# A change to a kernel

A Trainium2 kernel in raw Bass. Each change is traced through the code before it is run; then its result is given, and at the end why.

## The inputs

From the reference program:

~~~python
kernel_name = 'mk_vit_tower_d2_tok_img1024_r4_897436'
~~~

The reference program's inputs, by name, type and shape:

~~~text
x: float32 [32, 3, 96, 96]
L0_tok_W_lin: float32 [256, 768]
L0_tok_b_lin: float32 [256]
L0_tok_class_token: float32 [1, 1, 256]
L0_tok_position_embeddings: float32 [1, 37, 256]
L0_attn_cond_in_W: float32 [256, 128]
L0_attn_rot_theta: float32 [64]
L0_attn_cond_norm_w: float32 [128]
L0_attn_delta_W: float32 [128, 784]
L0_attn_qkv_ramp_logit: float32 [3, 256]
L0_attn_beta_ramp_logit: float32 [16]
L0_attn_ctrl_W: float32 [256, 1056]
L0_attn_ctrl_b: float32 [1056]
L0_attn_q_conv_w: float32 [256, 4]
L0_attn_k_conv_w: float32 [256, 4]
L0_attn_v_conv_w: float32 [256, 4]
L0_attn_out_norm_w: float32 [16]
L0_attn_out_proj_W: float32 [256, 256]
L0_attn_out_proj_b: float32 [256]
L0_ffn_w1: float32 [1024, 256]
L0_ffn_conv_w: float32 [1024, 1, 3]
L0_ffn_conv_b: float32 [1024]
L0_ffn_w2: float32 [256, 1024]
L1_attn_Wq: float32 [16, 16, 256]
L1_attn_bq: float32 [16, 16]
L1_attn_Wk: float32 [16, 16, 256]
L1_attn_bk: float32 [16, 16]
L1_attn_Wv: float32 [16, 16, 256]
L1_attn_bv: float32 [16, 16]
L1_ffn_gate_w: float32 [32, 256]
L1_ffn_gate_bias: float32 [32]
L1_ffn_w_gate: float32 [32, 128, 256]
L1_ffn_w_up: float32 [32, 128, 256]
L1_ffn_w_down: float32 [32, 256, 128]
L1_ffn_sh_gate: float32 [256, 256]
L1_ffn_sh_up: float32 [256, 256]
L1_ffn_sh_down: float32 [256, 256]
~~~

## The kernel

This version passes the check below. Parts that the changes do not touch are left out, as marked.

~~~python
from contextlib import ExitStack
import numpy as np
import concourse.bass as bass
from concourse import mybir
F32, F16, BF16 = mybir.dt.float32, mybir.dt.float16, mybir.dt.bfloat16
ALU = mybir.AluOpType
ACT = mybir.ActivationFunctionType
AX = mybir.AxisListType.X
B, S, D, H = 32, 37, 256, 16
DH = D // H
T = B * S
NP = S - 1
FK = 3 * 16 * 16 // 128
NCH = 4
BC = B // NCH
CH = BC * S
HG, HJ = 4, 4
# ... lines 18 to 20 left out
NE, NX = 32, 34
NT = (T + 127) // 128
TP = NT * 128
LAST = T - (NT - 1) * 128
BP = B // 2
HALF = T // 2
HT = (HALF + 127) // 128
LEAD = 4
MAGIC = 12582912.0
NEG = -1.0e30
WS = 256.0
AS = 16.0
# ... lines 33 to 40 left out
EVENTS = (
# ... lines 42 to 44 left out
    + ["consts", "ang", "trig", "ramp", "dw"]
    + ["wlinh", "wlinl", "xth", "xtl", "condh", "condl", "ctrlh", "ctrll", "dwh", "dwl", "wouth", "woutl", "wqkh",
       "wqkl", "gwh", "gwl"]
    + [f"ln{i}_{k}" for i in range(1, 5) for k in ("sq", "rec", "xh", "xl")]
    + ["states", "csq", "crec", "chh", "chl", "dbh", "dbl"]
    + ["conv", "post", "qksq", "qkrec", "kqh", "kql", "vh", "vl"]
    + ["decay", "km", "rload", "u", "bcopy", "ucopy", "later", "added", "prodq", "o", "qcol", "qadded", "ocopy", "oread",
       "osq", "oms", "ors", "on", "ogh", "ogl"]
    + ["wsum", "wq", "xabs", "am1", "mx1_tok", "xq", "fy", "fconv", "sil", "fabs", "am2", "mx2_tok", "scaled", "hq", "hqa", "wnorm", "wround", "mxpad", "taps"]
# ... lines 54 to 60 stand in the diff
    def add(key, who):
        count[who] += 1
        place[key] = (len(place), who, count[who])
    def norm(name, lead=None):
        for q in range(NCH + 1):
            if lead and q < NCH:
                lead(q)
            if q:
# ... lines 69 to 130 left out
GROUPS = [(t, min(t + 8, S)) for t in range(0, S, 8)]
# ... lines 132 to 173 left out
KK = 3 * DH
# ... lines 175 to 183 left out
def tower(nc, a, out, probe=None):
    place = plan_tiles()
    order = list(place)
    with ExitStack() as ctx:
        def sb(name, shape, dt=F32):
            return ctx.enter_context(nc.sbuf_tensor(name, shape, dt))
        def sem(name):
            return ctx.enter_context(nc.semaphore(name))
        ev = {name: sem(name) for name in EVENTS}
        own = {e: sem("own_" + e) for e in ("act", "dve", "pool")}
        filled = {"act": sem("filled_act"), "dve": sem("filled_dve"), "f2": sem("filled_f2")}
# ... lines 195 to 204 stand in the diff
            return banks[router_bank[key] if key in router_bank else place[key][0] % 8]
        def who(key):
            return place[key][1]
        def nth(key):
            return place[key][2]
        def full(eng, key):
            eng.wait_ge(filled[who(key)], nth(key))
        hT = sb("hT", [128, 2, T])
        xh = sb("xh", [128, 2, TP], F16)
        xl = sb("xl", [128, 2, TP], F16)
        ident = sb("ident", [128, 128])
        identh = sb("identh", [128, 128], F16)
        mean_ones = sb("mean_ones", [128, 128])
        spread = sb("spread", [128, 128])
# ... lines 219 to 237 left out
        def sm(name, i=0, rows=slice(0, 128)):
            return small[rows, SMALL[name][0] + i:SMALL[name][0] + i + 1]
        def after(eng, key):
            eng.wait_ge(emptied[who(key)], nth(key))
        def cols(q, n=CH):
            return slice(q * n, (q + 1) * n)
# ... lines 244 to 294 left out
        AB = carve(19100, HJ, 2, S, S)
        bvt = carve(12032, S, HJ, DH)
        ASB = carve(0, 2, S, 128, parts=74)
# ... lines 298 to 308 left out
        gate = carve(40744, 2, T)
# ... lines 310 to 350 left out
        W = carve(0, NX // 2, 2, 2, 3 * D, dt=F16)
        wraw = carve(39200, 2, 3 * D)
        cb_ = carve(27648, 2, HALF)
        sg = carve(29424, HALF)
        t1 = carve(30016, HALF)
        ah = carve(30608, 2, HALF, dt=F16)
        al = carve(31200, 2, HALF, dt=F16)
        LG = 34352
        scr = carve(LG, NT, NE)
        sc = carve(LG + 320, NT, NE)
        ps6 = carve(LG + 640, NT * 8, 6)
        gsc = carve(LG + 1120, NT, 8)
        cmp1 = carve(LG + 1200, NT, 8, 8)
        cmp2 = carve(LG + 1840, NT, 8, 8)
        rank = carve(LG + 2480, NT, 8)
        msk = carve(LG + 2560, NT, NE)
        top8 = carve(LG + 2880, NT, 8)
# ... lines 368 to 370 left out
        res = carve(LG, HT, D)
        cT = carve(38016, T, parts=32)
        gwr = carve(44060, 2, NE)
        gwh = carve(44124, 2, NE, dt=F16)
        gwl = carve(44156, 2, NE, dt=F16)
        gbias = carve(44188, NE)
        lower = carve(44220, 8, 8)
        PT_BANK, O_BANK = 4, 6
        def stack(eng, name, turns):
            for t in turns:
                c, h, p, i = TURNED[t]
                if turner(t) == name:
                    eng.wait_ge(ev["turned"], t + 1)
                    dst = (ks if i else qs)[:, 4 * c + p, 2 * CH * h:2 * CH * h + 2 * CH].rearrange("p (i t) -> p i t", i=2)
                    src = psum[0:64 + KK, turn_bank(t):turn_bank(t) + 2, 0:CH]
                    if name == "act":
                        eng.activation(dst, src, ACT.Copy).then_inc(ev["turned_act"], 1)
                    else:
                        eng.tensor_copy(dst, src).then_inc(ev["turned_dve"], 1)
# ... lines 390 to 396 left out
        def o_bank(k):
            return banks[O_BANK + k % 2][:, 0:16 * (DH + 1)].rearrange("p (x v) -> p x v", v=DH + 1)
        comb_dram = nc.dram_tensor("comb", [NE // 2, 2, 2, HALF], F32).ap()
        def added_by(s_, g):
            return sum(len(GROUPS) - 1 - x // 8 for x in range(s_)) + g - s_ // 8
        def row(s_, n=1):
            g = s_ // 8
            return bank(("R", g))[:, 64 * (s_ - 8 * g):64 * (s_ - 8 * g + n)]
        def column(eng, dst, kind, s_, t0, t1, u):
            w = t1 - t0
            a_ = AB[:, :, kind, t0:t1, s_].rearrange("p j t -> p t j").unsqueeze(3).to_broadcast([128, w, HJ, DH])
            u = u.unsqueeze(1).to_broadcast([128, w, HJ, DH])
            return eng.tensor_tensor(dst[:, 0:w * HJ * DH].rearrange("p (t j v) -> p t j v", j=HJ, v=DH), a_, u,
# ... lines 410 to 415 stand in the diff
        def moe_sp(sp):
            def weights(i, s_):
                sp.dma_start(wraw[:, s_], a["wmoe"][i, s_]).then_inc(ev[f"wraw{s_}"], 16)
            def combine(hf, i, s_):
                sp.dma_start(cb_[:, s_], comb_dram[i - 1, s_, hf:hf + 1].partition_broadcast(128)).then_inc(
                    ev[f"comb{s_}"], 16)
            for e in range(2, LEAD + 2):
                sp.wait_ge(ev["wlo"], e - 1)
                weights(e // 2, e % 2)
# ... lines 425 to 432 stand in the diff
            for hf in range(2):
                base = NX * hf
                if hf == 0:
                    with sp.Fori(1, (NX - LEAD - 2) // 2) as i:
                        for s_ in range(2):
                            sp.wait_ge(ev["t1"], i * 2 + (s_ + 1))
                            combine(hf, i + 1, s_)
                            sp.wait_ge(ev["wlo"], i * 2 + (s_ + LEAD + 1))
                            weights(i + (LEAD + 2) // 2, s_)
                    first = (NX - LEAD - 2) // 2
                else:
                    first = 1
                with sp.Fori(first, NX // 2 - 1) as i:
                    for s_ in range(2):
                        sp.wait_ge(ev["t1"], i * 2 + (base + s_ + 1))
                        combine(hf, i + 1, s_)
                if hf == 0:
                    for s_ in range(2):
                        sp.wait_ge(ev["t1"], NX - 1 + s_)
                        combine(1, 1, s_)
                sp.wait_ge(ev["res"], 3 * hf + 2)
                sp.dma_start(out_rows[hf * HALF:hf * HALF + 512].rearrange("(i p) d -> p i d", p=128),
                             res[:, 0:4]).then_inc(ev["stored"], 16)
                sp.wait_ge(ev["res"], 3 * hf + 3)
                sp.dma_start(out_rows[hf * HALF + 512:(hf + 1) * HALF], res[0:HALF - 512, 4]).then_inc(
                    ev["stored"], 16)
            sp.wait_ge(ev["stored"], 64)
        def weight_low(dve, i, s_, count):
            dve.wait_ge(ev["whi"], count)
            dve.scalar_tensor_tensor(W[:, i, s_, 1], wraw[:, s_], WS, W[:, i, s_, 0], ALU.mult, ALU.subtract).then_inc(
                ev["wlo"], 1)
        def weight_high(act, i, s_, count):
# ... lines 465 to 473 stand in the diff
                    act.wait_ge(ev["a"], e2 + s_)
                act.activation(sg.rearrange("p (c t) -> p c t", c=2), psum[:, GATE_UP:GATE_UP + 2, 0:CH], ACT.Silu,
                               scale=1.0 / WS).then_inc(ev["silu"], 1)
                if not first:
# ... lines 478 to 489 stand in the diff
                for n in range(3):
                    act.wait_ge(ev["outT"], 3 * hf + n + 1)
                    w, m = (2, 128) if n < 2 else (1, HALF - 512)
                    act.activation(res[0:m, 2 * n:2 * n + w], banks[ACC[n]][0:m, 0:w * D].rearrange(
# ... lines 494 to 508 stand in the diff
                    with act.Fori(1, first) as i:
                        for s_ in range(2):
                            turn(i * 2, s_, False, True)
                            weight_high(act, i + LEAD // 2, s_, i * 16 + 16 * (LEAD // 2 + 1))
                with act.Fori(first, NX // 2) as i:
                    for s_ in range(2):
                        turn(i * 2 + base, s_, False, True)
            rows_out(1)
        def moe_dve(dve, link):
            t1v = t1.rearrange("p (c t) -> p c t", c=2)
            up = psum[:, GATE_UP + 2:GATE_UP + 4, 0:CH]
            def gated(e2, s_):
                dve.wait_ge(ev["silu"], e2 + (s_ + 1))
                dve.wait_ge(ev["t1"], e2 + (s_ + 1))
                dve.tensor_tensor(t1, t1, sg, ALU.mult).then_inc(ev["a"], 1)
            def rest(e2, s_, first=False):
                if not first:
                    dve.wait_ge(ev["dn"], e2 + (s_ - 1))
                dve.wait_ge(ev["ah"], e2 + (s_ + 1))
                dve.tensor_tensor(al[:, s_], t1, ah[:, s_], ALU.subtract).then_inc(ev["al"], 1)
            def shared(hf, s_):
                e2 = NX * hf
                dve.wait_ge(ev["gu"], e2 + (s_ + 1))
                if hf or s_:
# ... lines 533 to 538 stand in the diff
            link(dve.tensor_tensor(ps6[:, :, 0:2], g4[:, :, 0:4:2], g4[:, :, 1:4:2], ALU.add))
            link(dve.tensor_tensor(ps6[:, :, 2:4], g4[:, :, 0:2], g4[:, :, 2:4], ALU.add))
# ... lines 541 to 555 stand in the diff
            for i in range(NT):
                link(dve.max(top8[:, i], msk[:, i]), hold=i == NT - 1)
# ... lines 558 to 565 stand in the diff
            link(dve.reciprocal(wtot[:, 1], wtot[:, 0]))
# ... lines 567 to 575 stand in the diff
                dve.wait_ge(ev["al"], e2 + s_)
                dve.tensor_tensor(t1v, up, cb_[:, s_].rearrange("p (c t) -> p c t", c=2), ALU.mult).then_inc(
                    ev["t1"], 1)
                gated(e2, s_)
                rest(e2, s_)
            for hf in range(2):
                base = NX * hf
                cbase = 16 * (NE // 2) * hf
                if hf:
                    for s_ in range(2):
                        shared(1, s_)
                        rest(base, s_)
                first = 1
                if hf == 0:
                    first = (NX - LEAD) // 2
                    with dve.Fori(1, first) as i:
                        for s_ in range(2):
                            turn(i * 2, s_, i * 16)
                            weight_low(dve, i + LEAD // 2, s_, i * 2 + (LEAD + s_ + 1))
                with dve.Fori(first, NX // 2) as i:
                    for s_ in range(2):
                        turn(i * 2 + base, s_, i * 16 + cbase)
                for x in range(4):
                    c, ch = x % 2, x // 2
                    if x == 0:
                        dve.wait_ge(ev["down0"], hf + 1)
                    elif x == 2:
                        dve.wait_ge(ev["dn"], NX * (hf + 1))
                    tokens = hT[:, c, hf * HALF + CH * ch:hf * HALF + CH * ch + CH]
# ... lines 605 to 623 stand in the diff
                        ins = pe.transpose(bk[0:32, 128 * (i % 4):128 * (i % 4) + w], wsel[0:w, i], ident[0:w, 0:w])
                    ins.then_inc(filled[who(("cT", n))], 1)
            def gate_up(hf, i, s_, e2, first):
                if hf == 0:
                    pe.wait_ge(ev["wlo"], e2 + (s_ + 1))
                if not first:
                    pe.wait_ge(ev["silu"], e2 + s_)
                    pe.wait_ge(ev["t1"], e2 + s_)
                for kind in range(2):
                    for ch in range(2):
                        cs = slice(hf * HALF + ch * CH, hf * HALF + (ch + 1) * CH)
                        for k in range(2):
                            ins = product(psum[:, GATE_UP + 2 * kind + ch, 0:CH], W[:, i, s_, 0, kind * D + 128 * k:kind * D + 128 * k + 128],
                                          W[:, i, s_, 1, kind * D + 128 * k:kind * D + 128 * k + 128], xh[:, k, cs], xl[:, k, cs], k == 0, k == 1)
                ins.then_inc(ev["gu"], 1)
            def down(i, s_, e2, start=False, stop=False, parts=range(4)):
                if 0 in parts:
                    pe.wait_ge(ev["al"], e2 + (s_ + 1))
                for x in parts:
                    c, ch = x % 2, x // 2
                    dst = psum[:, ACC[x], 0:CH]
                    high, low = (W[:, i, s_, kind, 2 * D + 128 * c:2 * D + 128 * c + 128] for kind in range(2))
                    pe.matmul(dst, high, ah[:, s_, cols(ch)], start=start, stop=False, skip_group_check=True)
                    pe.matmul(dst, high, al[:, s_, cols(ch)], start=False, stop=False, skip_group_check=True)
                    ins = pe.matmul(dst, low, ah[:, s_, cols(ch)], start=False, stop=stop, skip_group_check=True)
                    if stop and x == 1:
# ... lines 650 to 655 stand in the diff
                    for t, _, m in half_tiles(0)[2 * n:2 * n + 2]:
                        for c in range(2):
                            at = (t % 2) * D + 128 * c
                            ins = pe.transpose(banks[ACC[n]][0:m, at:at + 128],
                                               hT[:, c, hf * HALF + 128 * t:hf * HALF + 128 * t + m], ident[:])
# ... lines 661 to 679 stand in the diff
                    down(i, 0, i * 2 + base)
                down(NX // 2 - 1, 1, base + NX - 2, stop=True)
            rows_out(1)
        @block.sync
        def _(sp):
            def load(dst, src, name):
                sp.dma_start(dst, src).then_inc(ev[name], 16)
            load(small[:], a["small"], "l_small")
# ... lines 688 to 719 left out
            if probe:
                after(sp, PROBE[probe])
                sp.dma_start(out, hT[:]).then_inc(ev["stored"], 16)
                sp.wait_ge(ev["stored"], 16)
        @block.gpsimd
        def _(pool):
            chain = [0]
            def link(ins, hold=True):
                chain[0] += 1
                ins.then_inc(own["pool"], 1)
                if hold:
                    pool.wait_ge(own["pool"], chain[0])
            link(pool.memset(ident[:], 1.0))
            link(pool.affine_select(out=ident[:], in_=ident[:], pattern=[[-1, 128]], compare_op=ALU.is_equal, fill=0.0,
                                 base=0, channel_multiplier=1))
# ... lines 735 to 747 left out
            for q in range(4):
                v = heads[32 * q:32 * q + 32]
                link(pool.affine_select(out=v, in_=v, pattern=[[-8, 4], [-1, 8], [0, 16]], compare_op=ALU.is_equal, fill=0.0,
                                     base=0, channel_multiplier=1))
# ... lines 752 to 757 left out
            link(pool.affine_select(out=lower, in_=lower, pattern=[[-1, 8], [1, 8]], compare_op=ALU.is_ge, fill=1.0,
                                 base=0, channel_multiplier=0))
# ... lines 760 to 788 left out
            for s_ in range(S):
                pool.wait_ge(ev["ucopy"], s_ + 1)
                if s_ < QROWS:
# ... lines 792 to 794 left out
                    dst = prodq[:, s_ % 2, 0:HJ * DH * w].rearrange("p (j v s) -> p j v s", j=HJ, v=DH)
                    aq = AB[:, :, 1, s_, 0:w].unsqueeze(2).to_broadcast([128, HJ, DH, w])
                    pool.tensor_tensor(dst, aq, ut[:, :, :, 0:w], ALU.mult).then_inc(ev["prodq"], 1)
# ... lines 798 to 829 left out
        def _(act):
            chain = [0]
            def link(ins, hold=True):
                chain[0] += 1
                ins.then_inc(own["act"], 1)
                if hold:
                    act.wait_ge(own["act"], chain[0])
            def norm(name, split=True):
# ... lines 838 to 843 left out
                act.activation(sd, bank((name, "v"))[:, 0:CH], ACT.Sqrt, bias=eps[:, 0:1]).then_inc(emptied["act"], 1)
# ... lines 845 to 921 left out
            for j in range(HJ):
# ... lines 923 to 927 left out
                for c in range(2):
                    for n in range(len(ASPLIT)):
                        full(act, ("A", j, c, n))
                        b0, nb = ASTART[n], ASPLIT[n]
                        src = bank(("A", j, c, n))[0:74, 0:nb * 74].rearrange("p (b g s) -> p g s b", b=nb, g=2)
                        dst = ASB[:, j % 2].rearrange("p s (g b) -> p g s b", g=HG)[:, 2 * c:2 * c + 2, :, b0:b0 + nb]
# ... lines 934 to 962 left out
            for i, g in enumerate(QGROUPS):
                t0, t1 = GROUPS[g]
                act.wait_ge(ev["qadded"], t1)
                src = bank(("oq", g))[:, 0:64 * (t1 - t0)].rearrange("p (t j v) -> p t j v", j=HJ, v=DH)
# ... lines 967 to 1054 left out
        def _(dve):
            chain = [0]
            def link(ins, hold=True):
                chain[0] += 1
                ins.then_inc(own["dve"], 1)
                if hold:
                    dve.wait_ge(own["dve"], chain[0])
# ... lines 1062 to 1224 left out
            for j in range(HJ):
                if j + 1 < HJ:
                    mask_keys(j + 1, 1)
                for n_ in range(7):
# ... lines 1229 to 1233 left out
                    dst = AB[:, j, :, s0:S, s0:s0 + ns]
# ... lines 1235 to 1244 left out
            for s_ in range(S):
# ... lines 1246 to 1256 left out
                if inside:
# ... lines 1258 to 1262 left out
                    rest = row(s_ + 1, g1 - s_ - 1)
# ... lines 1264 to 1271 left out
                if s_ == WQ_AT - 2:
                    full(dve, ("ws",))
                    dve.tensor_scalar(wsum[:, 2:4], bank(("ws",))[:, 0:2], 1.0 / HID, 1e-5, ALU.mult, ALU.max).then_inc(emptied["dve"], 1)
                    after(dve, ("ws",))
                    dve.reciprocal(wsum[:, 0:2], wsum[:, 2:4]).then_inc(ev["wnorm"], 1)
            for i in range(2):
# ... lines 1278 to 1282 left out
                dve.tensor_reduce(oms[:, 0, tj].rearrange("p (t j) -> p t j", j=HJ), osq[:, ts], AX, ALU.add).then_inc(
                    ev["oms"], 1)
            for i in range(2):
# ... lines 1286 to 1291 left out
                dve.tensor_tensor(o[:, ts], o[:, ts], oms[:, 0, tj].rearrange("p (t j) -> p t j", j=HJ).unsqueeze(
                    3).to_broadcast([128, OPARTS[i + 1] - OPARTS[i], HJ, DH]), ALU.mult).then_inc(ev["on"], 1)
                dve.wait_ge(ev["on"], i + 1)
            for n_ in range(5):
# ... lines 1296 to 1299 left out
                dve.scalar_tensor_tensor(of, turned, sm("onw"), gf, ALU.mult, ALU.mult).then_inc(emptied["dve"], 1)
# ... lines 1301 to 1305 left out
            def op_evac(q):
                if q == 1:
                    dve.wait_ge(ev["wq"], 2)
                for c in range(2):
                    full(dve, ("op", c, q))
                    dve.scalar_tensor_tensor(hT[:, c, cols(q)], bank(("op", c, q))[:, 0:CH], sm("opb", c),
                                                     hT[:, c, cols(q)], ALU.add, ALU.add).then_inc(emptied["dve"], 1)
                    after(dve, ("op", c, q))
            def token_max(name):
                for n in range(3):
                    k, tail = min(4, NT - 4 * n), n == 2
                    full(dve, (name, "t", n))
                    bk = bank((name, "t", n)).rearrange("p (i f) -> p i f", f=128)
                    if tail:
                        link(dve.tensor_reduce(mxt[:, 0, 8:9], bk[:, 0:1], AX, ALU.max))
                        dve.tensor_reduce(mxt[0:LAST, 0, 9:10], bk[0:LAST, 1:2], AX, ALU.max).then_inc(emptied["dve"], 1)
                        after(dve, (name, "t", n))
                    else:
                        dve.tensor_reduce(mxt[:, 0, 4 * n:4 * n + 4], bk, AX, ALU.max).then_inc(emptied["dve"], 1)
# ... lines 1325 to 1335 left out
            for n in range(3):
# ... lines 1337 to 1339 left out
                dve.tensor_tensor(xc[:, :, x], xc[:, :, x], bank(("mx1", "r", n))[:, 0:w].unsqueeze(1).to_broadcast(
                    [128, 2, w]), ALU.mult).then_inc(emptied["dve"], 1)
# ... lines 1342 to 1348 left out
            for f in range(0, FC, 2):
                for x in (f, f + 1):
# ... lines 1351 to 1354 left out
                    for q in range(NCH):
                        full(dve, ("f1", x, q))
                        dve.scalar_tensor_tensor(fh[:, x % 2, cols(q)], bank(("f1", x, q))[:, 0:CH],
                                                 wsum[:, 2:3], mxb[:, cols(q)], ALU.mult, ALU.mult).then_inc(emptied["dve"], 1)
# ... lines 1359 to 1372 left out
            dve.wait_ge(ev["gwh"], 1)
            dve.tensor_tensor(gwl, gwr, gwh, ALU.subtract).then_inc(ev["gwl"], 1)
# ... lines 1375 to 1381 left out
            def f2_evac(q):
                for c in range(2):
# ... lines 1384 to 1386 left out
                    link(dve.scalar_tensor_tensor(ft[:, c, cols(q)], bank(("f2", c, q))[:, 0:CH], wsum[:, 3:4],
                                               mxb[:, cols(q)], ALU.mult, ALU.mult))
                    dve.tensor_tensor(hT[:, c, cols(q)], hT[:, c, cols(q)], ft[:, c, cols(q)], ALU.add).then_inc(emptied["f2"], 1)
            norm("ln3", lead=f2_evac)
            done = 0
            for c in range(2):
                for i, name, hi, lo in ((1, "bk", k1h, k1l), (0, "bq", q1h, q1l)):
                    for q in range(NCH):
                        done += 1
                        dve.wait_ge(ev["qk1h"], done)
                        dve.scalar_tensor_tensor(lo[:, c, cols(q)], bank(("qk1", i, c, q))[:, 0:CH], sm(name, c),
                                                 hi[:, c, cols(q)], ALU.add, ALU.subtract).then_inc(emptied["dve"], 1)
                if c == 0:
                    for n in range((VT + 1) // 2):
                        m, w = v_rows(n)
                        dve.wait_ge(ev["v1h"], n + 1)
                        dve.tensor_tensor(vt[0:m, 1, 2 * n:2 * n + w, :, 0:DH],
                                          bank(("v1", n))[0:m, 0:D * w].rearrange("p (i h v) -> p i h v", i=w, h=H),
                                          vt[0:m, 0, 2 * n:2 * n + w, :, 0:DH], ALU.subtract).then_inc(emptied["dve"], 1)
            stack(dve, "dve", range(FIRST_TURNS))
            for k in range(len(UNITS) + MIX_LAG):
                if k < len(UNITS):
                    dve.wait_ge(ev["att_s"], k + 1)
                    sc1 = s_banks(k)[0:101].rearrange("p i (h s) -> p i h s", s=S)
                    dve.tensor_reduce(pmax[0:101, k % 2].rearrange("p (i h) -> p i h", i=2), sc1, AX, ALU.max).then_inc(ev["att_max"], 1)
# ... lines 1412 to 1425 left out
                if x >= 0:
# ... lines 1427 to 1429 left out
                    dve.tensor_tensor(o1[0:101, 2 * n:2 * n + 2, 8 * c:8 * c + 8],
                                      o_bank(x)[0:101, :, 0:DH].rearrange("p (i h) v -> p i h v", i=2),
                                      orec[0:101, x % 2].rearrange("p (i h) -> p i h", i=2).unsqueeze(3).to_broadcast([101, 2, 8, DH]),
                                      ALU.mult).then_inc(ev["att_n"], 1)
                if k in LOW_AT:
                    e = LOW_AT.index(k)
                    weight_low(dve, e // 2, e % 2, e + 1)
            def turned_back(q):
# ... lines 1438 to 1453 stand in the diff
            norm("ln4", lead=turned_back, meanwhile=last_lows)
            moe_dve(dve, link)
        @block.tensor
        def _(pe):
            def fill(key):
                n = place[key][0]
                if key in moved:
                    after(pe, moved[key][1])
                elif n >= 8:
                    after(pe, order[n - 8])
                return bank(key)
            def product(dst, wh, wl, mh, ml, start, stop):
                pe.matmul(dst, wh, mh, start=start, stop=False)
                pe.matmul(dst, wh, ml, start=False, stop=False)
                return pe.matmul(dst, wl, mh, start=False, stop=stop)
            def norm(name, source, lead=None):
                for q in range(NCH + 1):
                    if lead and q < NCH:
                        lead(q)
                    if q:
# ... lines 1474 to 1477 left out
                        pe.matmul(ps, mean_ones[:], hT[:, 1, cols(x)], start=False, stop=True).then_inc(
                            filled[who((name, "m", x))], 1)
                bk = fill((name, "v"))
# ... lines 1481 to 1485 left out
                ins.then_inc(filled[who((name, "v"))], 1)
                pe.wait_ge(ev[name + "_rec"], 1)
                for q in range(NCH):
                    rows = slice(32 * q, 32 * q + 32)
                    pe.matmul(fill((name, "r", q))[:, 0:CH], spread[rows], sd[rows], start=True, stop=True).then_inc(filled[who((name, "r", q))], 1)
# ... lines 1491 to 1493 left out
            def tokens(q):
                pe.wait_ge(ev["xtl"], q + 1)
                for c in range(2):
# ... lines 1497 to 1501 left out
                    ins.then_inc(filled[who(("tok", c, q))], 1)
            norm("ln1", lambda q: ("tok", 1, q), tokens)
            pe.wait_ge(ev["condl"], 1)
            for i in range(2):
                for q in range(NCH):
# ... lines 1507 to 1511 left out
                    ins.then_inc(filled[who(("p", i, q))], 1)
            pe.wait_ge(ev["ctrll"], 1)
            for c in range(2):
                for q in range(NCH):
# ... lines 1516 to 1520 left out
                    ins.then_inc(filled[who(("g", c, q))], 1)
            pe.wait_ge(ev["csq"], 1)
            bk = fill(("cv",))
            for q in range(NCH):
                ins = pe.matmul(bk[32 * q:32 * q + 32, 0:CH], mean_ones[:, 0:32], r2[:, cols(q)], start=True, stop=True)
            ins.then_inc(filled[who(("cv",))], 1)
            pe.wait_ge(ev["crec"], 1)
            for q in range(NCH):
                rows = slice(32 * q, 32 * q + 32)
                pe.matmul(fill(("cr", q))[:, 0:CH], spread[rows], r3[rows, 0:CH], start=True, stop=True).then_inc(filled[who(("cr", q))], 1)
# ... lines 1531 to 1537 left out
            for q in range(NCH):
                w = slice(3 * D, 3 * D + 32)
                control(fill(("db", q))[0:32, 0:CH], w, w, q).then_inc(filled[who(("db", q))], 1)
            for m in range(6):
                for q in range(NCH):
                    w = slice(m * 128, (m + 1) * 128)
                    control(fill(("qkv", m, q))[:, 0:CH], w, w, q).then_inc(filled[who(("qkv", m, q))], 1)
                if m == 1:
                    pe.wait_ge(ev["dbl"], 1)
                    ps = fill(("dbT",))
                    for t in range(S):
                        for hg in range(HG):
                            dst = ps[32 * hg:32 * hg + 32, 8 * t:8 * t + 8]
# ... lines 1551 to 1553 left out
                    ins.then_inc(filled[who(("dbT",))], 1)
            bk = fill(("n2",))
# ... lines 1556 to 1560 left out
            ins.then_inc(filled[who(("n2",))], 1)
            pe.wait_ge(ev["qkrec"], 1)
            for m in range(4):
                for q in range(NCH):
                    rows = slice(32 * q, 32 * q + 32)
                    pe.matmul(fill(("n2r", m, q))[:, 0:CH], heads[rows, m].rearrange("p i r -> p (i r)"), nrm[rows],
                              start=True, stop=True).then_inc(filled[who(("n2r", m, q))], 1)
            pe.wait_ge(ev["vl"], 2)
            for n_ in range(5):
                ps = fill(("vT", n_))
                for t in range(8 * n_, min(8 * n_ + 8, S)):
                    for hg in range(HG):
                        dst = ps[32 * hg:32 * hg + 32, 64 * (t % 8):64 * (t % 8) + 64]
# ... lines 1574 to 1576 left out
                ins.then_inc(filled[who(("vT", n_))], 1)
            for key in AORDER:
# ... lines 1579 to 1594 left out
                ins.then_inc(filled[who(key)], 1)
# ... lines 1596 to 1636 left out
            def out_projection(q):
                for c in range(2):
# ... lines 1639 to 1644 left out
                    ins.then_inc(filled[who(("op", c, q))], 1)
            def token_max(name):
                for n in range(3):
                    if name == "mx1" and n < 2:
                        pe.wait_ge(ev["am1"], 2 * n + 2)
                    bk = fill((name, "t", n))
# ... lines 1651 to 1653 left out
                    ins.then_inc(filled[who((name, "t", n))], 1)
                for x, (kind, row) in enumerate((("r", 1), ("m", 3))):
                    pe.wait_ge(ev[name + "_tok"], x + 1)
                    for n in range(3):
                        bk = fill((name, kind, n))
# ... lines 1659 to 1663 left out
                        ins.then_inc(filled[who((name, kind, n))], 1)
# ... lines 1665 to 1690 left out
            for f in range(FC):
# ... lines 1692 to 1695 left out
                for q in range(NCH):
                    for c in range(2):
# ... lines 1698 to 1700 left out
                        if f == FC - 1:
                            ins.then_inc(filled[who(("f2", c, q))], 1)
            norm("ln3", lambda q: ("f2", 1, q))
            pe.wait_ge(ev["wqkl"], 1)
            for c in range(2):
                for i in (1, 0):
                    for q in range(NCH):
# ... lines 1708 to 1714 left out
                        ins.then_inc(filled[who(("qk1", i, c, q))], 1)
                if c == 0:
                    for n in range((VT + 1) // 2):
                        bk = fill(("v1", n))
# ... lines 1719 to 1724 left out
                        ins.then_inc(filled[who(("v1", n))], 1)
# ... lines 1726 to 1794 left out
                    turn_halves(t)
                if 0 <= k - TURN_LAG < len(UNITS):
                    turn_probs(k - TURN_LAG)
                if k >= MIX_LAG:
                    mix(k - MIX_LAG)
            pe.wait_ge(ev["att_n"], len(UNITS))
            def turn_back(q):
                for n in (2 * q, 2 * q + 1):
# ... lines 1803 to 1809 stand in the diff
            norm("ln4", lambda q: ("OT", 2 * q + 1), turn_back)
            moe_pe(pe, product)
def lay_out(i):
    f = {k: np.asarray(v) for k, v in i.items()}
    chunk = lambda w, k: np.ascontiguousarray(w.reshape(k, 128, -1).transpose(1, 0, 2))
    x = f["x"].reshape(B, 3, 6, 16, 6, 16).transpose(1, 3, 5, 0, 2, 4).reshape(3 * 256, B * NP)
    a = {"xt": chunk(x, FK), "wlin": chunk(f["L0_tok_W_lin"].T, FK)}
    ci = f["L0_attn_cond_in_W"]
# ... lines 1818 to 1829 left out
    gu = [np.concatenate([halves(f["L1_ffn_sh_" + n]), f["L1_ffn_w_" + n]]) for n in ("gate", "up")]
    gu = [w.transpose(0, 2, 1).reshape(NX, 2, 128, 128).transpose(0, 2, 1, 3).reshape(NX, 128, D) for w in gu]
    dn = np.concatenate([halves(f["L1_ffn_sh_down"].T).transpose(0, 2, 1), f["L1_ffn_w_down"]])
# ... lines 1833 to 1870 left out
~~~

## The check

Each version is built for the chip and then run in the instruction-level simulator with its race detector on. The run must end, and the outputs must be finite and agree with the reference within bounds. A version can fail by a data race, a semaphore race, a deadlock, NaN or inf, wrong values, a read of memory that it has not written, or a refusal by the build. The simulator fills memory that was never written with NaN and refuses most reads of bytes that still belong to an earlier tile. The race detector takes semaphore waits and drains, with what follows from them, as order. Queue order serves between TensorE's matmuls and transposes, except in the row-tile case below; on another engine it does not order a compute instruction's write after an earlier compute instruction's read, whatever the distance. It also counts as data races, when nothing orders them, two engines on one PSUM bank and 32-partition quadrant, reads included; two matmuls from different row tiles of one tiling mode into one bank and quadrant; and two Pool instructions in which different Q7 cores both read or both write the same 16 partitions, the cores being counted from each operand's start partition. A wait on an engine's compute instruction covers its earlier compute instructions. Most reads of SBUF or PSUM bytes last written under another tensor's name are refused, padding included.

## Change 1, to the kernel above

~~~diff
--- before.py
+++ after.py
@@ -54,7 +54,7 @@
     + ["pad1", "qk1h", "v1h", "v_one"]
     + ["v3", "turned", "turned_act", "turned_dve"]
     + ["att_s", "att_max", "att_e", "att_p", "att_hi", "att_lo", "att_t", "att_pa", "att_pb", "att_o", "att_n"]
-    + ["combine", "whi", "wlo", "gu", "silu", "t1", "a", "ah", "al", "dn", "down0", "summed", "outT", "res"]
+    + ["combine", "whi", "wlo", "gu", "silu", "t1", "a", "ah", "al", "dn", "down0", "summed", "spread", "spread_out", "outT", "res"]
 )
 def plan_tiles():
     place, count = {}, {"act": 0, "dve": 0, "f2": 0, "oq": 0}
@@ -195,10 +195,11 @@
         emptied = {"act": sem("emptied_act"), "dve": sem("emptied_dve"), "f2": sem("emptied_f2"), "row": ev["bcopy"], "oq": ev["oread"]}
         psum = ctx.enter_context(nc.psum_tensor("psum", [128, 8, 512], F32))
         banks = [psum[:, i] for i in range(8)]
-        router_bank = {("lg",): 7, **{("cT", n): 7 for n in range(3)}}
+        router_bank = {("lg",): 1, ("cT", 0): 7, ("cT", 1): 0, ("cT", 2): 1}
         n0 = place[("f2", 0, 0)][0]
         moved = {("f2", 0, 3): (n0 + 4, order[n0 - 4]), ("f2", 1, 3): (n0 + 7, order[n0 - 1]),
-                 ("ln3", "m", 0): (n0, ("f2", 0, 0)), ("ln3", "m", 1): (n0 + 1, ("f2", 1, 0))}
+                 ("ln3", "m", 0): (n0, ("f2", 0, 0)), ("ln3", "m", 1): (n0 + 1, ("f2", 1, 0)),
+                 ("ln4", "r", 2): (0, ("ln4", "v")), ("ln4", "r", 3): (7, ("ln4", "m", 3))}
         def bank(key):
             if key in moved:
                 return banks[moved[key][0] % 8]
@@ -410,6 +411,7 @@
                                      ALU.mult)
         block = ctx.enter_context(nc.Block())
         GATE_UP, ACC = 3, (0, 1, 2, 7)
+        SPREAD = (2, 7, 0, 1)
         out_rows = out.rearrange("b s d -> (b s) d")
         def half_tiles(hf):
             return [(i, hf * HALF + 128 * i, min(128, HALF - 128 * i)) for i in range(HT)]
@@ -425,8 +427,6 @@
             after(sp, ("cT", 2))
             sp.dma_start(comb_dram.rearrange("i s h t -> (i s) (h t)"), cT).then_inc(ev["comb_out"], 16)
             sp.wait_ge(ev["comb_out"], 16)
-            for s_ in range(2):
-                combine(0, 1, s_)
             for s_ in range(2):
                 sp.wait_ge(ev["wlo"], s_ + LEAD + 1)
                 weights((LEAD + 2) // 2, s_)
@@ -465,9 +465,6 @@
             act.wait_ge(ev[f"wraw{s_}"], count)
             act.activation(W[:, i, s_, 0], wraw[:, s_], ACT.Copy, scale=WS).then_inc(ev["whi"], 1)
         def moe_act(act, link):
-            full(act, ("lg",))
-            act.activation(scr, bank(("lg",))[:, 0:NT * NE].rearrange("p (i e) -> p i e", e=NE), ACT.Sigmoid).then_inc(emptied["act"], 1)
-            after(act, ("lg",))
             def turn(e2, s_, first, loop):
                 act.wait_ge(ev["gu"], e2 + (s_ + 1))
                 if not first or s_:
@@ -478,12 +475,46 @@
                     act.wait_ge(ev["dn"], e2 + (s_ - 1))
                 act.wait_ge(ev["a"], e2 + (s_ + 1))
                 act.activation(ah[:, s_], t1, ACT.Copy).then_inc(ev["ah"], 1)
-            def combine_rows():
-                for n in range(3):
-                    w = min(512, T - 512 * n)
-                    full(act, ("cT", n))
-                    act.activation(cT[:, 512 * n:512 * n + w], bank(("cT", n))[0:32, 0:w], ACT.Copy).then_inc(emptied["act"], 1)
-                    after(act, ("cT", n))
+            def combine_row(n):
+                w = min(512, T - 512 * n)
+                full(act, ("cT", n))
+                act.activation(cT[:, 512 * n:512 * n + w], bank(("cT", n))[0:32, 0:w], ACT.Copy).then_inc(emptied["act"], 1)
+            def first_combine(x):
+                s_, ch = x // 2, x % 2
+                act.wait_ge(ev["spread"], x + 1)
+                ins = act.activation(cb_[:, s_, cols(ch)], banks[SPREAD[x]][:, 0:CH], ACT.Copy)
+                if ch:
+                    ins.then_inc(ev[f"comb{s_}"], 16)
+                else:
+                    ins.then_inc(ev["spread_out"], 1)
+            def gate(e):
+                act.wait_ge(ev["gu"], e + 1)
+                if e:
+                    act.wait_ge(ev["a"], e)
+                act.activation(sg.rearrange("p (c t) -> p c t", c=2), psum[:, GATE_UP:GATE_UP + 2, 0:CH], ACT.Silu,
+                               scale=1.0 / WS).then_inc(ev["silu"], 1)
+            def high(e):
+                act.wait_ge(ev["a"], e + 1)
+                act.activation(ah[:, e], t1, ACT.Copy).then_inc(ev["ah"], 1)
+            def router():
+                gate(0)
+                full(act, ("lg",))
+                act.activation(scr, bank(("lg",))[:, 0:NT * NE].rearrange("p (i e) -> p i e", e=NE), ACT.Sigmoid).then_inc(emptied["act"], 1)
+                high(0)
+                gate(1)
+                act.wait_ge(ev["al"], 1)
+                act.activation(t1.rearrange("p (c t) -> p c t", c=2), psum[:, GATE_UP + 2:GATE_UP + 4, 0:CH], ACT.Copy,
+                               scale=AS / WS).then_inc(ev["t1"], 1)
+                for x in range(2):
+                    weight_high(act, LEAD // 2, x, 16 * (LEAD // 2 + 1))
+                combine_row(0)
+                high(1)
+                combine_row(1)
+                first_combine(0)
+                first_combine(1)
+                combine_row(2)
+                first_combine(2)
+                first_combine(3)
             def rows_out(hf):
                 if hf:
                     act.wait_ge(ev["stored"], 32)
@@ -494,15 +525,12 @@
                         "p (i d) -> p i d", d=D), ACT.Copy).then_inc(ev["res"], 1)
             for hf in range(2):
                 base = NX * hf
-                for s_ in range(2):
-                    turn(base, s_, hf == 0, False)
-                    if hf and s_ == 0:
-                        rows_out(0)
-                    if hf == 0 and s_ == 0:
-                        for x in range(2):
-                            weight_high(act, LEAD // 2, x, 16 * (LEAD // 2 + 1))
-                    elif hf == 0:
-                        combine_rows()
+                if hf:
+                    turn(base, 0, False, False)
+                    rows_out(0)
+                    turn(base, 1, False, False)
+                else:
+                    router()
                 first = 1
                 if hf == 0:
                     first = (NX - LEAD) // 2
@@ -533,6 +561,7 @@
                     dve.wait_ge(ev["al"], e2 + s_)
                 dve.tensor_scalar(t1v, up, AS / WS, None, ALU.mult).then_inc(ev["t1"], 1)
                 gated(e2, s_)
+            shared(0, 0)
             after(dve, ("lg",))
             link(dve.tensor_tensor(sc, scr, gbias.unsqueeze(1).to_broadcast([128, NT, NE]), ALU.add))
             g4 = sc.rearrange("p i (g e) -> p (i g) e", e=4)
@@ -541,15 +570,13 @@
             link(dve.tensor_tensor(ps6[:, :, 4:5], g4[:, :, 0:1], g4[:, :, 3:4], ALU.add))
             link(dve.tensor_tensor(ps6[:, :, 5:6], g4[:, :, 1:2], g4[:, :, 2:3], ALU.add))
             link(dve.tensor_reduce(gsc.rearrange("p i g -> p (i g)"), ps6, AX, ALU.max))
-            other = gsc.unsqueeze(2).to_broadcast([128, NT, 8, 8])
-            own = gsc.unsqueeze(3).to_broadcast([128, NT, 8, 8])
-            link(dve.tensor_tensor(cmp1, other, own, ALU.is_gt))
-            link(dve.tensor_tensor(cmp2, other, own, ALU.is_equal))
-            link(dve.tensor_tensor(cmp2, cmp2, lower.unsqueeze(1).to_broadcast([128, NT, 8, 8]), ALU.mult))
-            link(dve.tensor_tensor(cmp1, cmp1, cmp2, ALU.add))
-            link(dve.tensor_reduce(rank, cmp1, AX, ALU.add))
-            link(dve.tensor_scalar(rank, rank, 3.5, None, ALU.is_lt))
-            shared(0, 0)
+            for i in range(NT):
+                link(dve.max(rank[:, i], gsc[:, i]), hold=i == NT - 1)
+            link(dve.tensor_scalar(rank[:, :, 4:8], rank[:, :, 4:8], 0.0, NEG, ALU.mult, ALU.add))
+            rest(0, 0, True)
+            for i in range(NT):
+                link(dve.match_replace(top8[:, i], rank[:, i], gsc[:, i], -NEG), hold=i == NT - 1)
+            link(dve.tensor_scalar(rank, top8, -NEG, None, ALU.is_equal))
             link(dve.tensor_tensor(msk.rearrange("p i (g e) -> p i g e", e=4), sc.rearrange("p i (g e) -> p i g e", e=4),
                                 rank.unsqueeze(3).to_broadcast([128, NT, 8, 4]), ALU.mult))
             link(dve.tensor_scalar(msk, msk, 0.0, None, ALU.add))
@@ -558,8 +585,6 @@
             for i in range(NT):
                 link(dve.match_replace(repl[:, i], top8[:, i], msk[:, i], NEG), hold=i == NT - 1)
             link(dve.tensor_scalar(repl, repl, NEG, None, ALU.is_equal))
-            rest(0, 0, True)
-            shared(0, 1)
             link(dve.tensor_tensor(wsel, repl, scr, ALU.mult))
             link(dve.tensor_reduce(wtot[:, 0], wsel, AX, ALU.add))
             link(dve.tensor_scalar(wtot[:, 0], wtot[:, 0], 1e-20, None, ALU.add))
@@ -567,9 +592,10 @@
             link(dve.tensor_scalar(wtot[:, 1], wtot[:, 1], 2.5 * AS / WS, None, ALU.mult))
             dve.tensor_tensor(wsel, wsel, wtot[:, 1].unsqueeze(2).to_broadcast([128, NT, NE]), ALU.mult).then_inc(ev["combine"], 1)
             dve.wait_ge(ev["combine"], 1)
+            gated(0, 1)
+            weight_low(dve, LEAD // 2, 0, LEAD + 1)
             rest(0, 1, True)
-            for x in range(2):
-                weight_low(dve, LEAD // 2, x, LEAD + x + 1)
+            weight_low(dve, LEAD // 2, 1, LEAD + 2)
             def turn(e2, s_, count):
                 dve.wait_ge(ev["gu"], e2 + (s_ + 1))
                 dve.wait_ge(ev[f"comb{s_}"], count)
@@ -605,19 +631,21 @@
                     dve.scalar_tensor_tensor(tokens, psum[:, ACC[x], 0:CH], 1.0 / (AS * WS), tokens, ALU.mult,
                                              ALU.add).then_inc(ev["summed"], 1)
         def moe_pe(pe, product):
-            pe.wait_ge(ev["gwl"], 1)
-            pe.wait_ge(ev["ln4_xl"], NCH)
-            bk = bank(("lg",))
-            for i in range(NT):
-                for k in range(2):
-                    w = slice(128 * i, 128 * i + 128)
-                    ins = product(bk[:, NE * i:NE * i + NE], xh[:, k, w], xl[:, k, w], gwh[:, k], gwl[:, k], k == 0,
-                                  k == 1)
-            ins.then_inc(filled[who(("lg",))], 1)
+            def logits():
+                pe.wait_ge(ev["gwl"], 1)
+                bk = bank(("lg",))
+                for i in range(NT):
+                    pe.wait_ge(ev["ln4_xl"], (min(128 * i + 128, T) - 1) // CH + 1)
+                    for k in range(2):
+                        w = slice(128 * i, 128 * i + 128)
+                        ins = product(bk[:, NE * i:NE * i + NE], xh[:, k, w], xl[:, k, w], gwh[:, k], gwl[:, k], k == 0,
+                                      k == 1)
+                ins.then_inc(filled[who(("lg",))], 1)
             def combine_rows():
                 pe.wait_ge(ev["combine"], 1)
                 for n in range(3):
-                    after(pe, ("cT", n - 1) if n else ("lg",))
+                    if n == 0:
+                        after(pe, ("lg",))
                     bk = bank(("cT", n))
                     for i in range(4 * n, min(4 * n + 4, NT)):
                         w = min(128, T - 128 * i)
@@ -650,6 +678,14 @@
                         ins.then_inc(ev["down0"], 1)
                 if 3 in parts:
                     ins.then_inc(ev["dn"], 1)
+            def first_combine():
+                for x in range(4):
+                    s_, ch = x // 2, x % 2
+                    after(pe, ("cT", ch))
+                    if SPREAD[x] == 1:
+                        after(pe, ("cT", 2))
+                    pe.matmul(banks[SPREAD[x]][:, 0:CH], ident[0:32, s_:s_ + 1].to_broadcast([32, 128]),
+                              cT[:, cols(ch)], start=True, stop=True).then_inc(ev["spread"], 1)
             def rows_out(hf):
                 for n in range(3):
                     pe.wait_ge(ev["summed"], 4 * hf + (2, 4, 4)[n])
@@ -661,19 +697,28 @@
                     ins.then_inc(ev["outT"], 1)
             for hf in range(2):
                 base = NX * hf
-                gate_up(hf, 0, 0, base, hf == 0)
-                if hf:
+                if hf == 0:
+                    pe.wait_ge(ev["ln4_xl"], 2)
+                    gate_up(0, 0, 0, 0, True)
+                    logits()
+                    gate_up(0, 0, 1, 0, False)
+                    gate_up(0, 1, 0, 2, False)
+                    combine_rows()
+                    first_combine()
+                    pe.wait_ge(ev["spread_out"], 2)
+                    for s_ in range(2):
+                        pe.wait_ge(ev[f"comb{s_}"], 16)
+                    down(0, 0, 0, start=True)
+                    down(0, 1, 0)
+                    gate_up(0, 1, 1, 2, False)
+                    down(1, 0, 2)
+                else:
+                    gate_up(hf, 0, 0, base, False)
                     rows_out(0)
-                gate_up(hf, 0, 1, base, False)
-                if hf:
+                    gate_up(hf, 0, 1, base, False)
                     pe.wait_ge(ev["res"], 3)
                     down(0, 0, base, start=True)
-                else:
-                    down(0, 0, base, start=True, parts=range(3))
-                    combine_rows()
-                    after(pe, ("cT", 2))
-                    down(0, 0, base, start=True, parts=(3,))
-                with pe.Fori(1, NX // 2) as i:
+                with pe.Fori(1 if hf else 2, NX // 2) as i:
                     gate_up(hf, i, 0, i * 2 + base, False)
                     down(i - 1, 1, i * 2 + (base - 2))
                     gate_up(hf, i, 1, i * 2 + base, False)
@@ -1438,16 +1483,13 @@
                 for n in (2 * q, 2 * q + 1):
                     full(dve, ("OT", n))
                     for c in range(2):
-                        src = bank(("OT", n))[:, c * 202:c * 202 + 202].rearrange("p (b t) -> p b t", t=101)
-                        dst = hT[:, c, 4 * n * S:4 * (n + 1) * S].rearrange("p (b r t) -> p r b t", r=2, t=S)
-                        for r in range(2):
-                            ins = dve.scalar_tensor_tensor(dst[:, r], src[:, :, 64 * r:64 * r + S], sm("bv", c), dst[:, r],
-                                                       ALU.add, ALU.add)
-                            if c and r:
-                                ins.then_inc(emptied["dve"], 1)
-                                after(dve, ("OT", n))
-                            else:
-                                link(ins)
+                        src = bank(("OT", n))[:, 256 * c:256 * c + 256].rearrange("p (x u) -> p x u", u=64)[:, :, 0:S]
+                        dst = hT[:, c, 4 * n * S:4 * (n + 1) * S].rearrange("p (x t) -> p x t", t=S)
+                        ins = dve.scalar_tensor_tensor(dst, src, sm("bv", c), dst, ALU.add, ALU.add)
+                        if c:
+                            ins.then_inc(emptied["dve"], 1)
+                        else:
+                            link(ins, hold=False)
             def last_lows():
                 for e in range(len(LOW_AT), LEAD):
                     weight_low(dve, e // 2, e % 2, e + 1)
@@ -1803,7 +1845,7 @@
                     bk = fill(("OT", n))
                     for c in range(2):
                         for i in range(2):
-                            ins = pe.transpose(bk[:, 202 * c + 101 * i:202 * c + 101 * i + 101],
+                            ins = pe.transpose(bk[:, 256 * c + 128 * i:256 * c + 128 * i + 101],
                                                o1[0:101, 2 * n + i].rearrange("p h v -> p (h v)")[
                                                    :, 128 * c:128 * c + 128], ident[0:101, 0:101])
                     ins.then_inc(filled[who(("OT", n))], 1)
~~~

### Trace

1. Hunks in order.
 - EVENTS: adds "spread" and "spread_out".
 - router_bank: lg to bank 1, cT0/1/2 to banks 7/0/1. moved: ln4 r2 to bank 0 after ln4 v, ln4 r3 to bank 7 after ln4 m3.
 - SPREAD = (2, 7, 0, 1).
 - SP: the two first combine DMAs go.
 - ACT: moe_act gets `router()`, with gate, high, combine_row and first_combine; ACT also makes the second t1.
 - DVE: shared(0,0) first; group ranking by max/match_replace; shared(0,1) becomes gated(0,1).
 - PE: gate_up ahead of logits, spread matmuls, peeled trip, loop from 2.
 - turned_back and turn_back: OT stride 101 becomes 128, one DVE instruction per c, inner waits dropped.

2. Banks at the end of ln4. The plan adds OT and m keys through norm; some lines are left out. The order implied by the leads is OT0–3, m0, OT4, OT5, m1, OT6, OT7, m2, m3, v, r0–r3. With v in bank 0 and m3 in bank 7, as the moved entries imply, OT0 is bank 4, m1 is 3, OT6/OT7 are 4/5, m2 is 6, and r0/r1 are 1/2. Old r2/r3 would sit in 3/4, under gate_up; hence the moves. `fill` waits on v for r2 and on m3 for r3, so both overwrites follow the reads.

3. Does the early gate_up hit a live bank? It writes 3–6 after `pe.wait_ge(ev["ln4_xl"], 2)`. That needs r0 and r1, which need v, which needs all four chunks centred, so m1, m2, OT6 and OT7 are read. DVE may still read r3 in bank 7, which is another bank. The tokens used are 0..591, chunks 0 and 1 (CH 296): covered.

4. Logits in bank 1. r0 was read before xl 1. Tile i waits (min(128i+128,1184)-1)//296+1: i=0 gives 1, i=2 gives 2, i=4 gives 3, i=9 gives 4. Each tile's columns are ready; 320 columns fit the bank.

5. First two experts, by semaphore. PE gu=1. ACT gate(0): silu=1. DVE shared(0,0): t1=1, then a=1 after silu 1. PE gate_up(0,0,1) waits silu 1, t1 1: the readers of banks 3–6 are done. ACT sigmoid, then high(0) waits a 1: ah=1. DVE rest(0,0) waits ah 1: al=1. ACT gate(1) waits gu 2 and a 1, so sg has been read; silu=2. `act.wait_ge(ev["al"], 1)` precedes ACT's write of t1.

6. Is that t1 write after ACT's own read in high(0)? Queue order would not do. But al=1 was raised by DVE after it waited for ah≥1, the completion of that read, and DVE's own read raised al. Both are ordered. gated(0,1) waits silu 2 and t1 2. The t1 semaphore now has two raisers: ACT's second follows DVE's first through al, and DVE's third comes after its wait for 2. No wait can be met by a different increment.

7. Deadlock around the router. DVE needs lg emptied, then ah 1, and reaches combine=1 with nothing further from ACT. PE passes gate_up(0,1,0) on wlo 3, silu 2, t1 2, then combine_rows. ACT's weight_high waits wraw 48, from SP's e=4 and e=5, which need wlo 3 and 4, already given by last_lows. combine_row(0) follows, then high(1) needs a=2 from gated(0,1), whose inputs ACT has already raised. weight_low needs whi 5 and 6, raised earlier. No cycle.

8. combine_rows writes banks 7, 0, 1. r3 and r2 were read before xl 4; lg is covered by `after(pe, ("lg",))`. cT2 in bank 1 needs only that.

9. Spread matmuls. x=0: bank 2 after cT0; r1 long read. x=1: bank 7 after cT1, which covers cT0's read. x=2: bank 0, cT1's read already waited for at x=1. x=3: bank 1 after cT2. ACT goes cT1, spread 1, spread 2, cT2, spread 3, spread 4; PE never needs a later one. Columns 296..591 need cT0 and cT1 (0..1023): `after(pe, ("cT", ch))` with ch=1 closes it. Value: column s_ of the identity, repeated 128 times, gives row s_ of cT on every partition, the same as comb_dram[0, s_, 0]. Operands are SBUF float32 with K=32 from partition 0; the repeated column is a step of zero in the free dimension.

10. down(0,0,start=True) overwrites banks 0, 1, 2, 7. PE waits spread_out 2 (x=0, x=2), comb0 16 (x=1), comb1 16 (x=3): all four ACT reads are covered.

11. comb counts. ACT adds 16 to comb0 by a compute instruction. The Trainium skill lists compute increments as by 1, so an engine increment of 16 is a question for the builder; no printed line shows a refusal, and the value is only a count here. Next DMA into cb_[:,0] waits t1≥3, which DVE raises after comb0≥16, so the increments are ordered. Half 0 totals 1+15 per slot, 256, matching cbase 256.

12. Loop handover. Peeled: down(0,0) al 1, down(0,1) al 2, gate_up(0,1,1) silu 3 and t1 3, down(1,0) al 3. DVE turn(2,0) needs gu 3, given before. ACT turn(2,0) needs dn 1. Loop i=2: gate_up wlo 5, t1 4; down(1,1) al 4. A middle trip i=8 is as before, and the last down(16,1) is untouched.

13. Group choice. `dve.max` over 8 groups sorts them; entries 4:8 become NEG; match_replace marks the first four with 1e30; is_equal gives 1/0. NEG is not in gsc, so nothing else matches. Ties take the first occurrence, as `lower` did. top8 is read under a held link before its later reuse. Each chain of ten ends with hold.

14. OT layout. Writes at 256c+128i, 101 wide, up to column 484. Reads x=0..3 at 64x..64x+36: x=1 ends at 100, x=3 at 228. Only written columns are read. x = 2i+r matches the old (b r t). For the dropped `after`: PE's mean matmul waits on OT 2q+1's emptying, and DVE's later read of hT waits on that mean, which carries the order; c=0 and c=1 write different halves of hT.

15. sg and t1 are now written while the last ln4 chunks may still be in DVE. Whether a norm temporary shares that carve space stands in left-out lines; nothing printed shows it.

16. Weighing: no fault was found in the printed lines. The riskiest new access is down's overwrite of banks 0, 1, 2, 7 against ACT's spread reads, closed by `pe.wait_ge(ev["spread_out"], 2)` and the comb waits. Remaining doubt: the compute increment of 16 and unseen carve overlaps. The forecast is a pass.

Verdict before the run: it passes the check (chance of passing: 80 in 100).

### Result

The version passed the check. It also gave the right result on a Trainium2 chip.

## Why change 1 passed

A near version failed with a data race:

~~~text
PsumBankConflict: PSUM bank conflict (core 0): PE WRITE(psum) and the earlier DVE READ(psum) both use PSUM bank 7, partitions 0-31, and nothing orders them: the earlier instruction is DVE instruction #637 and engine PE is only synchronized with DVE instructions through #636.
Prior Instruction I-2872 : DVE TensorTensor wait:S[filled_dve]>=178 out=[dt.float32@arena_set+34988:[[44800, 128], [1184, 2], [1, 296]]] in=[dt.float32@arena_set+34988:[[44800, 128], [1184, 2], [1, 296]], dt.float32@psum_set+3584:[[4096, 128], [0, 2], [1, 296]]] op=AluOpType.mult  update:S[emptied_dve]++1
[cut]
~~~

From that version to this one:

~~~diff
--- before.py
+++ after.py
@@ -196,5 +196,5 @@
         psum = ctx.enter_context(nc.psum_tensor("psum", [128, 8, 512], F32))
         banks = [psum[:, i] for i in range(8)]
-        router_bank = {("lg",): 7, ("cT", 0): 7, ("cT", 1): 0, ("cT", 2): 1}
+        router_bank = {("lg",): 1, ("cT", 0): 7, ("cT", 1): 0, ("cT", 2): 1}
         n0 = place[("f2", 0, 0)][0]
         moved = {("f2", 0, 3): (n0 + 4, order[n0 - 4]), ("f2", 1, 3): (n0 + 7, order[n0 - 1]),
~~~

The delicate place is the logits bank. `logits()` no longer waits once for all of `NCH`: each tile waits only for its own chunk, `(min(128 * i + 128, T) - 1) // CH + 1`, after `pe.wait_ge(ev["ln4_xl"], 2)`. The first tiles may therefore start while DVE is still reading the last ln4 chunk from PSUM.

`("ln4", "r", 3)` is moved to bank 7 and r2 to bank 0. `("lg",): 1` puts the logits in the bank of r0, which was read before chunk 0 reached `ln4_xl`.

The near version differs only in `("lg",): 7`. Its message names a DVE TensorTensor multiply reading `psum_set+3584`, which is 7 × 512, bank 7, 296 columns wide: the r3 read. PE was synchronized only through #636, and the read is #637. The message does not print the PE write, but only the bank of `("lg",)` differs between the two versions, so it is a logits matmul.

The deciding rule comes from the message: two engines on one bank and the same partitions need an order. The PSUM page of the Trainium skill says such a collision is a real hardware error. In the kernel before the change r3 was not yet moved to bank 7 (by step 2 it sat in bank 4), and `pe.wait_ge(ev["ln4_xl"], NCH)` came before every logits matmul, so lg in bank 7 was safe. Bank 7 is still used by `("cT", 0)`, but only after `("lg",)` and thus after all four chunks.

The trace in hindsight. Step 4 decided it: "r0 was read before xl 1", with the bank map of step 2 putting r0 in bank 1 and r3 in bank 7. Step 16 ranked the spread banks above this place, though the near version broke at the logits bank. Recounted: 592 tokens, tile waits 1, 2, 3, 4, 320 logit columns, `comb` 256.

The result settles step 11: the builder takes a compute increment of 16, although the skill overview says compute semaphores go by 1. It also settles step 15: no clash showed between `sg` or `t1` and ln4. Steps 2, 14 and 15 rested partly on left-out norm lines.

To carry over. When one wait for all chunks is split into waits per chunk, list which PSUM bank each later chunk's reader on another engine still holds, and check that the early matmuls write only banks whose readers are covered by the smaller wait.
